# A change to a kernel

A Trainium2 kernel in raw Bass. Each change is traced through the code before it is run; then its result is given, and at the end why.

## The inputs

The reference program's inputs, by name, type and shape:

~~~text
x: float32 [32, 128, 128]
ctx_2048: float32 [32, 128, 256]
L0_attn_attn_mask: int32 [2, 256]
L0_attn_W_q: float32 [16, 128, 64]
L0_attn_W_k: float32 [16, 128, 64]
L0_attn_W_v: float32 [16, 128, 64]
L0_attn_W_o: float32 [16, 64, 128]
L0_attn_b_q: float32 [16, 64]
L0_attn_b_k: float32 [16, 64]
L0_attn_b_v: float32 [16, 64]
L0_attn_b_o: float32 [128]
L0_attn_ln_w: float32 [128]
L0_attn_ln_b: float32 [128]
L0_xattn_w_qkv: float32 [384, 128]
L0_xattn_w_proj: float32 [128, 128]
L0_xattn_b_proj: float32 [128]
L0_ffn_gate_w: float32 [8, 128]
L0_ffn_gate_proj_w: float32 [8, 256, 128]
L0_ffn_up_proj_w: float32 [8, 256, 128]
L0_ffn_down_proj_w: float32 [8, 128, 256]
~~~

## The kernel

This version passes the check below. Parts that the changes do not touch are left out, as marked.

~~~python
from contextlib import ExitStack
import concourse.bass as bass
from concourse import mybir
F32 = mybir.dt.float32
BF16 = mybir.dt.bfloat16
F16 = mybir.dt.float16
U32 = mybir.dt.uint32
I32 = mybir.dt.int32
ALU = mybir.AluOpType
ACT = mybir.ActivationFunctionType
AX_X = mybir.AxisListType.X
P = 128
NB = 32
D = 128
H = 16
E1 = 64
PAIRS = H // 2
G1 = 4
HPG = H // G1
E2 = D // H
G2 = 8
KEYS2 = 2 * P
NE = 8
HID = 256
HT = HID // P
TOPK = 2
TOKENS = NB * P
CAPACITY = int(1.25 * TOKENS / NE)
CB = 4
NC = NB // CB
EPS = 1e-5
X1_SCALE = 16.0
NORM_SCALE = 256.0
W_SCALE = 256.0
H_SCALE = 16.0
MASKED = -3.0e38
VGAP = 32
VPAD = VGAP - E2
def head2(n):
    return 4 * (n % 4) + n // 4
PT_ON_VECTOR = (6,)
SCORE_BANKS2 = (0, 1, 5, 0, 1, 5, 0, 1)
def peel(body, b, steps):
    body(b, b % 2, lambda k: 0 <= b + k < NB, steps)
def run_batches(eng, first, last, body, steps, after={}):
    for b in range(first, 3):
        peel(body, b, steps)
        if b in after:
            after[b]()
    with eng.Fori(3, NB - 3, 2) as i:
        body(i, 1, lambda k: True, steps)
        body(i + 1, 0, lambda k: True, steps)
    for b in range(NB - 3, last):
        peel(body, b, steps)
def run_joined(self_attention, cross_attention):
    for b, ahead in ((NB - 2, -2), (NB - 1, -1)):
        for g in range(G1):
            peel(self_attention, b, (g,))
            peel(cross_attention, ahead, (2 * g, 2 * g + 1))
    peel(self_attention, NB, range(G1))
def back(b, parity, g, k, n):
    off, unit = divmod(g - k, n)
    return off, unit, (parity + off) % 2
def build(nc, x, ctx, W_q, W_k, W_v, W_o, b_q, b_k, b_v, b_o, ln_w, ln_b, w_qkv, w_proj, b_proj,
          gate_w, gate_proj_w, up_proj_w, down_proj_w, out):
    es = ExitStack()
    with es:
        def sb(name, shape, dt=F32):
            return es.enter_context(nc.sbuf_tensor(name, shape, dt))
        def sem(name):
            return es.enter_context(nc.semaphore(name))
# ... lines 72 to 74 left out
        xnT_hi = sb("xnT_hi", [P, NB, P], F16)
        xnT_lo = sb("xnT_lo", [P, NB, P], F16)
        ident = sb("ident", [P, P])
        ident_b = sb("ident_b", [P, P], BF16)
        ident_h = sb("ident_h", [P, P], F16)
        causal = sb("causal", [P, HPG, P], BF16)
        neg_half = sb("neg_half", [P, 1])
# ... lines 82 to 91 left out
        bq = sb("bq", [P, PAIRS])
        bk = sb("bk", [P, PAIRS])
        bv = sb("bv", [P, PAIRS])
        bo = sb("bo", [P, D])
        bp = sb("bp", [P, D])
        raw_b = sb("raw_b", [PAIRS, 3, P])
# ... lines 98 to 109 left out
        qz = sb("qz", [P, 2, PAIRS, 2, P])
        kT = sb("kT", [P, 2, PAIRS, P])
        v1 = sb("v1", [P, 2, H * E1])
        probs = sb("probs", [P, 4, 512])
        probsT = sb("probsT", [P, 4, 512])
        zT = sb("zT", [P, PAIRS, P])
        nmax = sb("nmax", [P, 8, 4])
# ... lines 117 to 162 left out
        ps = [es.enter_context(nc.psum_tensor(f"ps{i}", [P, 512], F32)) for i in range(8)]
# ... lines 164 to 169 left out
        a_bn = sem("a_bn"); a_mv = sem("a_mv"); a_ve = sem("a_ve"); a_rstd = sem("a_rstd")
        a_z = sem("a_z"); a_bo = sem("a_bo"); a_xn = sem("a_xn")
        a_xT = sem("a_xT"); a_xTe = sem("a_xTe"); a_xhi = sem("a_xhi"); a_xlo = sem("a_xlo"); a_fill = sem("a_fill"); a_evq = sem("a_evq"); a_evv = sem("a_evv")
        a_s = sem("a_s"); a_max = sem("a_max"); a_exp = sem("a_exp"); a_rinv = sem("a_rinv")
        a_norm = sem("a_norm"); a_pT = sem("a_pT"); a_pTe = sem("a_pTe")
        a_zz = sem("a_zz"); a_ze = sem("a_ze"); a_o = sem("a_o"); a_res = sem("a_res")
        b_bn = sem("b_bn"); b_mv = sem("b_mv"); b_ve = sem("b_ve"); b_rstd = sem("b_rstd")
# ... lines 177 to 193 left out
        def bcast(ap, n):
            return ap.unsqueeze(2).to_broadcast([ap.shape[0], ap.shape[1], n])
        @block.sync
        def _(sp):
            xr = x.rearrange("b t d -> t b d")
            sp.dma_start(x_all[:, 0:4, :], xr[:, 0:4, :]).then_inc(ld_x0, 16)
            for dst, src, loaded in ((wq, W_q, ld_w[0]), (wk, W_k, ld_w[1]), (wv, W_v, ld_w[2])):
                sp.dma_start(dst[:, :, :], src.rearrange("h d e -> d h e")).then_inc(loaded, 16)
            for a in range(2):
                wo_r = W_o.rearrange("(t a) e d -> a e t d", a=2)
                sp.dma_start(wo[64 * a:64 * a + 64, :, :], wo_r[a]).then_inc(ld_wo, 16)
            sp.dma_start(raw_s[:, 0:3, :], w_qkv.rearrange("(c p) d -> p c d", p=P)).then_inc(ld_s, 16)
            sp.dma_start(raw_s[:, 3, :], w_proj).then_inc(ld_s, 16)
            sp.dma_start(raw_s[0:NE, 4, :], gate_w).then_inc(ld_s, 16)
            sp.dma_start(x_all[:, 4:NB, :], xr[:, 4:NB, :]).then_inc(ld_x1, 16)
            def context(b, parity, valid, steps):
                if valid(1):
                    n, np_ = b + 1, (parity + 1) % 2
                    if valid(0):
                        sp.wait_ge(ld_ctx, 16 * n)
                    if valid(-1):
                        sp.wait_ge(b_keys4, n - 1)
                        sp.wait_ge(b_vc, n - 1)
                    sp.dma_start(ctx_row[:, np_, :], ctx[n, :, :]).then_inc(ld_ctx, 16)
            run_batches(sp, -1, NB - 1, context, None)
            sp.wait_ge(a_zz, G1 * NB)
            sp.dma_start(raw_gu[:, 0:16, :], gate_proj_w.rearrange("e (c p) d -> p (e c) d", p=P)).then_inc(ld_raw, 16)
            sp.dma_start(raw_gu[:, 16:32, :], up_proj_w.rearrange("e (c p) d -> p (e c) d", p=P)).then_inc(ld_raw, 16)
            sp.dma_start(raw_d.rearrange("p (e c) h -> p e (c h)", c=HT),
                         down_proj_w.rearrange("e d h -> d e h")).then_inc(ld_raw, 16)
            for c in range(1):
                sp.wait_ge(f_acc, NE)
                sp.dma_start(out_r[:, 0:CB, :], x_all[:, 0:CB, :]).then_inc(stored, 16)
            with sp.Fori(1, NC) as c:
                sp.wait_ge(f_acc, NE * c + NE)
                sp.dma_start(out_r[:, bass.ds(CB * c, CB), :], x_all[:, bass.ds(CB * c, CB), :]).then_inc(stored, 16)
            sp.wait_ge(stored, 16 * NC)
        @block.gpsimd
        def _(pool):
# ... lines 233 to 247 left out
            nc.gpsimd.affine_select(out=upto[:, :], in_=upto[:, :], compare_op=ALU.is_ge, fill=0.0, base=0,
                                    pattern=[[1, P]], channel_multiplier=-1).then_inc(c_sel, 1)
            pool.wait_ge(c_sel, 5)
            nc.gpsimd.tensor_copy(rev[:, :], rev_i[:, :]).then_inc(c_sel, 1)
            nc.gpsimd.affine_select(out=hmask[:, :, :], in_=hmask[:, :, :], compare_op=ALU.is_ge, fill=0.0, base=E2 - 1,
                                    pattern=[[32, 4], [E2, 4]], channel_multiplier=-1).then_inc(c_sel, 1)
            nc.gpsimd.tensor_copy(ident_b[:, :], ident[:, :]).then_inc(c_sel, 1)
            nc.gpsimd.tensor_copy(ident_h[:, :], ident[:, :]).then_inc(c_sel, 1)
            def self_attention(b, parity, valid, steps):
                for g in steps:
                    if g == 3 and valid(2):
                        n = b + 2
                        pool.wait_ge(a_xTe, n + 1)
                        if valid(1):
                            pool.wait_ge(a_fill, 6 * b + 12)
                        pool.sem_inc(alone)
                        nc.gpsimd.tensor_copy(xT_hi[:, :], xT[:, :]).then_inc(a_xhi, 1)
                        pool.wait_ge(a_xhi, n + 1)
                        nc.gpsimd.tensor_tensor(xT_lo[:, :], xT[:, :], xT_hi[:, :], ALU.subtract).then_inc(a_xlo, 1)
                    off, u, _ = back(b, parity, g, 1, G1)
                    if valid(off):
                        t = G1 * (b + off) + u
                        pool.wait_ge(a_rinv, t + 1)
                        pr = probs[:, u, :].rearrange("p (h k) -> p h k", h=HPG)
                        nc.gpsimd.tensor_tensor(pr, pr, bcast(rinv[:, u, :], P), ALU.mult).then_inc(a_norm, 1)
                    if valid(2):
                        n = b + 2
                        if g < 2:
                            pool.wait_ge(a_mv, 2 * n + g + 1)
                            pool.sem_inc(alone)
                            nc.gpsimd.tensor_scalar(ve[:, g:g + 1], mv[:, g, 1:2], EPS, None,
                                                    ALU.add).then_inc(a_ve, 1)
                            pool.wait_ge(a_ve, 2 * n + g + 1)
                            nc.gpsimd.tensor_tensor(rstd[:, g:g + 1], ve[:, g:g + 1], neg_half[:, :],
                                                    ALU.pow).then_inc(a_rstd, 1)
                    if valid(0) and g == 3:
                        if not valid(-1):
                            pool.wait_ge(bo_ready, 1)
                        pool.wait_ge(a_z, b + 1)
                        nc.gpsimd.tensor_tensor(x_all[:, b, :], x_all[:, b, :], bo[:, :], ALU.add).then_inc(a_bo, 1)
# ... lines 288 to 340 left out
            def prepare():
                nc.gpsimd.memset(vm[:, :, :, :], 0.0).then_inc(zeroed_v, 1)
                pool.wait_ge(zeroed_v, 1)
                pool.wait_ge(ld_bo, 32)
# ... lines 345 to 352 left out
            def experts(c, first):
                for e in range(NE):
                    t = NE * c + e
                    pool.wait_ge(f_hi, HT * t + 1)
                    if not (first and e < 2):
                        pool.wait_ge(f_y, t - 1)
                    nc.gpsimd.tensor_tensor(h_lo[:, e % 2, 0, :], hT[:, 0, :], h_hi[:, e % 2, 0, :],
                                            ALU.subtract).then_inc(f_lo0, 1)
# ... lines 361 to 364 left out
        def _(act):
# ... lines 366 to 371 left out
            for i, w in enumerate((wq, wk, wv)):
                act.wait_ge(ld_w[i], 16)
                nc.scalar.activation(w1_hi[:, i, :, :], w[:, :, :], ACT.Copy, scale=W_SCALE).then_inc(w1_hi_done, 1)
            def self_attention(b, parity, valid, steps):
                for g in steps:
                    off, u, _ = back(b, parity, g, 3, G1)
                    if valid(off):
                        t = G1 * (b + off) + u
                        act.wait_ge(a_zz, t + 1)
                        if u == 0 and valid(off - 1):
                            act.wait_ge(a_o, b + off)
                        nc.scalar.copy(zT[:, 2 * u:2 * u + 2, :], ps[6][:, 0:2 * P]).then_inc(a_ze, 1)
                    off, u, _ = back(b, parity, g, 2, G1)
                    if valid(off):
                        t = G1 * (b + off) + u
                        act.wait_ge(a_pT, t + 1)
                        nc.scalar.copy(probsT[:, u % 2, :], ps[2 + u % 2][:, :]).then_inc(a_pTe, 1)
                    if valid(0):
                        t = G1 * b + g
                        act.wait_ge(a_max, t + 1)
                        for i in range(HPG):
                            last = nc.scalar.activation(probs[:, g, i * P:(i + 1) * P],
                                                        ps[g % 2][:, i * P:(i + 1) * P], ACT.Exp,
                                                        bias=nmax[:, g, i:i + 1],
                                                        accum_out=rsum[:, g, i:i + 1])
                        last.then_inc(a_exp, 1)
                    if g == 2 and valid(1):
                        n, np_ = b + 1, (parity + 1) % 2
                        for half in range(2):
                            act.wait_ge(a_fill, 6 * n + 5 + half)
                            nc.scalar.activation(v1[:, np_, 512 * half:512 * half + 512], ps[4 + half][:, :], ACT.Copy,
                                                 scale=1.0 / (X1_SCALE * W_SCALE)).then_inc(a_evv, 1)
            def cross_attention(b, parity, valid, steps):
                for g in steps:
                    off, u, _ = back(b, parity, g, 2, G2)
                    if valid(off) and u not in PT_ON_VECTOR:
                        t = G2 * (b + off) + u
                        act.wait_ge(b_pT, t + 1)
                        nc.scalar.copy(probsT[:, u % 4, :], ps[2 + u % 2][:, :]).then_inc(b_pTa, 1)
                    if valid(0):
                        t = G2 * b + g
                        act.wait_ge(b_max, t + 1)
                        for i in range(2):
                            last = nc.scalar.activation(probs[:, g % 4, i * KEYS2:(i + 1) * KEYS2],
                                                        ps[SCORE_BANKS2[g]][:, i * KEYS2:(i + 1) * KEYS2], ACT.Exp,
                                                        bias=nmax[:, g, i:i + 1],
                                                        accum_out=rsum2[:, parity, 2 * g + i:2 * g + i + 1])
                        last.then_inc(b_exp, 1)
                    if valid(1):
                        n = b + 1
                        if g == 2:
                            act.wait_ge(b_fill, 3 * n + 2)
                            if valid(0):
                                act.wait_ge(b_pack, 3 * n)
                            nc.scalar.copy(q_hi[:, :, :], ps[4][:, :]).then_inc(b_hi, 1)
                        if g == 5:
                            act.wait_ge(b_fill, 3 * n + 3)
                            nc.scalar.copy(k_hi[:, :, :], ps[4][:, :]).then_inc(b_hi, 1)
# ... lines 430 to 441 left out
            def experts(c, first):
                for e in range(NE):
                    for i in range(HT):
                        n = HT * NE * c + HT * e + i
                        act.wait_ge(f_gu, n + 1)
                        if not (first and e == 0):
                            act.wait_ge(f_h, n - 1)
                        nc.scalar.activation(silu[:, i, :], ps[i][:, :], ACT.Silu,
                                             scale=1.0 / (NORM_SCALE * W_SCALE)).then_inc(f_s, 1)
                    for i in range(HT):
                        n = HT * NE * c + HT * e + i
                        act.wait_ge(f_h, n + 1)
                        if not (first and e < 2):
                            act.wait_ge(f_y, NE * c + e - 1)
                        nc.scalar.copy(h_hi[:, e % 2, i, :], hT[:, i, :]).then_inc(f_hi, 1)
            experts(0, True)
            with act.Fori(1, NC) as c:
                experts(c, False)
        @block.vector
        def _(dve):
            dve.wait_ge(ln_T, 1)
            nc.vector.tensor_scalar(lnwb[:, :], ps[1][:, 0:2], X1_SCALE, None, ALU.mult).then_inc(ln_ready, 1)
            dve.wait_ge(ln_ready, 1)
            def self_attention(b, parity, valid, steps):
                for g in steps:
                    if g == 3 and valid(2):
                        dve.wait_ge(a_xT, b + 3)
                        if valid(1):
                            dve.wait_ge(a_xlo, b + 2)
                        nc.vector.tensor_scalar(xT[:, :], ps[7][:, 0:P], lnwb[:, 0:1], lnwb[:, 1:2],
                                                ALU.mult, ALU.add).then_inc(a_xTe, 1)
                    if valid(0):
                        t = G1 * b + g
                        dve.wait_ge(a_s, t + 1)
                        nc.vector.reduce_max(nmax[:, g, :], ps[g % 2][:, :].rearrange("p (h k) -> p h k", h=HPG),
                                             AX_X, negate=True).then_inc(a_max, 1)
                    off, u, _ = back(b, parity, g, 1, G1)
                    if valid(off):
                        t = G1 * (b + off) + u
                        dve.wait_ge(a_exp, t + 1)
                        nc.vector.reciprocal(rinv[:, u, :], rsum[:, u, :]).then_inc(a_rinv, 1)
                    if valid(1) and g < 2:
                        n, np_ = b + 1, (parity + 1) % 2
                        for half in range(2):
                            dve.wait_ge(a_fill, 6 * n + 2 * g + half + 1)
                            tiles = ps[4 + half][:, :].rearrange("p (t q) -> p t q", t=4)
                            own = slice(4 * half, 4 * half + 4)
                            if g == 0:
                                for a in range(2):
                                    r = slice(64 * a, 64 * a + 64)
                                    last = nc.vector.scalar_tensor_tensor(
                                        out=qz[r, np_, own, a, :], in0=tiles[r],
                                        scalar=E1 ** -0.5 / (X1_SCALE * W_SCALE), in1=bcast(bq[r, own], P),
                                        op0=ALU.mult, op1=ALU.add)
                            else:
                                last = nc.vector.scalar_tensor_tensor(
                                    out=kT[:, np_, own, :], in0=tiles, scalar=1.0 / (X1_SCALE * W_SCALE),
                                    in1=bcast(bk[:, own], P), op0=ALU.mult, op1=ALU.add)
                            last.then_inc(a_evq, 1)
                    if valid(2):
                        n = b + 2
                        if g == 0:
# ... lines 504 to 518 left out
                        if g == 2:
                            dve.wait_ge(a_rstd, 2 * n + 2)
                            nc.vector.tensor_scalar(xn[:, :], zln[:, :], mv[:, 1, 0:1], rstd[:, 1:2],
                                                    ALU.subtract, ALU.mult).then_inc(a_xn, 1)
                    if g == 3 and valid(-1):
                        n = b - 1
                        dve.wait_ge(a_o, n + 1)
                        dve.wait_ge(a_bo, n + 1)
                        nc.vector.tensor_tensor(x_all[:, n, :], ps[7][:, P:2 * P], x_all[:, n, :],
                                                ALU.add).then_inc(a_res, 1)
            def prepare():
                nc.vector.memset(qz[:, :, :, :, :], 0.0).then_inc(zeroed_q, 1)
                dve.wait_ge(b1_T, 1)
                nc.vector.tensor_scalar(bq[:, :], ps[1][:, 0:PAIRS], E1 ** -0.5, None, ALU.mult)
                nc.vector.tensor_copy(bk[:, :], ps[1][:, PAIRS:2 * PAIRS])
                nc.vector.tensor_copy(bv[:, :], ps[1][:, 2 * PAIRS:3 * PAIRS]).then_inc(b1_ready, 1)
                dve.wait_ge(b1_ready, 1)
                dve.wait_ge(zeroed_q, 1)
                for i, w in enumerate((wq, wk, wv)):
                    dve.wait_ge(w1_hi_done, i + 1)
                    nc.vector.scalar_tensor_tensor(out=w1_lo[:, i, :, :], in0=w[:, :, :], scalar=W_SCALE,
                                                   in1=w1_hi[:, i, :, :], op0=ALU.mult,
                                                   op1=ALU.subtract).then_inc(w1_split, 1)
            def prepare_cross():
                nc.vector.tensor_copy(bv_wide.rearrange("p (t q) -> p t q", t=PAIRS),
                                      bcast(bv[:, :], P)).then_inc(bv_spread, 1)
                dve.wait_ge(raw_T, 1)
                nc.vector.tensor_copy(wqkvT[:, :, :], ps[3][:, 0:3 * P]).then_inc(raw_ev, 1)
                nc.vector.tensor_copy(wprojT[:, :], ps[3][:, 3 * P:4 * P]).then_inc(raw_ev, 1)
                dve.wait_ge(raw_ev, 2)
                for dst, i, f in ((wqR, 0, E2 ** -0.5), (wkR, 1, 1.0)):
                    for q4 in range(4):
                        nc.vector.tensor_scalar(dst[:, q4, :, :], wqkvT[:, i, 32 * q4:32 * q4 + 32].unsqueeze(1)
                                                .to_broadcast([P, 4, 32]), f, None, ALU.mult).then_inc(rep_ready, 1)
                dve.wait_ge(bvo, 1)
                dve.wait_ge(ld_bo, 32)
                nc.vector.tensor_scalar(gateT[:, :], ps[6][:, P:P + NE], 1.0 / NORM_SCALE, None,
                                        ALU.mult).then_inc(raw_ev, 1)
                nc.vector.tensor_tensor(bo[:, :], ps[6][:, 0:P], bo[:, :], ALU.add).then_inc(bo_ready, 1)
                nc.vector.memset(low_q[0:64, :], 0.0)
                nc.vector.memset(low_q[64:P, :], -1.0).then_inc(zeroed, 1)
                for a in range(4):
                    last = nc.vector.memset(low_k[32 * a:32 * a + 32, :], -float(a % 2))
                last.then_inc(zeroed, 1)
                dve.wait_ge(c_sel, 9)
                nc.vector.reduce_sum(jmask[:, :], hmask[:, :, :].rearrange("p a j -> p j a"), AX_X).then_inc(zeroed, 1)
                dve.wait_ge(zeroed, 3)
                dve.wait_ge(zeroed_v, 1)
            def pack(dst, hi, bank, low):
                return nc.vector.scalar_tensor_tensor(out=dst, in0=hi, scalar=low[:, :], in1=bank,
                                                      op0=ALU.mult, op1=ALU.add)
            def cross_attention(b, parity, valid, steps):
                n, np_ = b + 1, (parity + 1) % 2
                quads = ps[4][:, :].rearrange("p (g q) -> p g q", g=4)
                for g in steps:
# ... lines 574 to 643 left out
                    if g == 7 and valid(-1):
                        dve.wait_ge(d_rstd, b)
                        nc.vector.tensor_scalar(xn3[:, :], x_all[:, b - 1, :], mv[:, 3, 0:1], rstd[:, 3:4],
                                                ALU.subtract, ALU.mult).then_inc(d_xn, 1)
            dve.wait_ge(ld_x0, 16)
            run_batches(dve, -2, NB - 2, self_attention, range(G1), {-2: prepare, -1: prepare_cross})
            dve.wait_ge(a_res, NB - 3)
            run_joined(self_attention, cross_attention)
            dve.wait_ge(a_res, NB)
            run_batches(dve, 0, NB + 2, cross_attention, range(G2))
            dve.wait_ge(d_lge, NB)
            r_count = [0]
            def then(ins):
                r_count[0] += 1
                ins.then_inc(r_step, 1)
                dve.wait_ge(r_step, r_count[0])
            def over_e(ap):
                return ap.unsqueeze(2).to_broadcast([P, NB, NE])
# ... lines 662 to 714 left out
            def experts(c, first):
                for e in range(NE):
                    t = NE * c + e
                    for i in range(HT):
                        dve.wait_ge(f_s, HT * t + i + 1)
                        if not (first and e == 0):
                            dve.wait_ge((f_lo0, f_lo1)[i], t)
                        nc.vector.scalar_tensor_tensor(out=hT[:, i, :], in0=ps[2 + i][:, :],
                                                       scalar=H_SCALE / (NORM_SCALE * W_SCALE), in1=silu[:, i, :],
                                                       op0=ALU.mult, op1=ALU.mult).then_inc(f_h, 1)
                    dve.wait_ge(f_hi, HT * t + HT)
                    nc.vector.tensor_tensor(h_lo[:, e % 2, 1, :], hT[:, 1, :], h_hi[:, e % 2, 1, :],
                                            ALU.subtract).then_inc(f_lo1, 1)
                    if e > 0:
                        add_up(c, e - 1, not (first and e == 1))
                    elif not first:
                        add_up(c - 1, NE - 1, True)
# ... lines 732 to 736 left out
        def _(pe):
            def mm(o, l, r, start=True, stop=True, **kw):
                return nc.tensor.matmul(o, l, r, start=start, stop=stop, **kw)
            def self_attention(b, parity, valid, steps):
                for g in steps:
                    if g == 3 and valid(2):
                        pe.wait_ge(a_xn, b + 3)
                        if valid(-2):
                            pe.wait_ge(a_res, b - 1)
                        nc.tensor.transpose(ps[7][:, 0:P], xn[:, :], ident[:, :]).then_inc(a_xT, 1)
                    if g == 2 and valid(0) and not valid(-1):
                        pe.wait_ge(raw_ev, 3)
                        pe.wait_ge(rep_ready, 8)
                        pe.wait_ge(bo_ready, 1)
                    if valid(0):
                        t = G1 * b + g
                        if g == 0:
                            pe.wait_ge(a_evq, 4 * b + 4)
                        if g >= 2 or valid(-1):
                            pe.wait_ge(a_exp, t - 1)
                        bank = ps[g % 2]
                        mm(bank[:, :], ident_b[:, :], causal[:, :, :].rearrange("p h k -> p (h k)"), True, False)
                        for i in range(HPG):
                            h = HPG * g + i
                            last = mm(bank[:, i * P:(i + 1) * P], qz[:, parity, h // 2, h % 2, :],
                                      kT[:, parity, h // 2, :], False, i == HPG - 1)
                        last.then_inc(a_s, 1)
                    off, u, par = back(b, parity, g, 3, G1)
                    if valid(off):
                        t = G1 * (b + off) + u
                        pe.wait_ge(a_pTe, t + 1)
                        if u == 0:
                            pe.wait_ge(a_evv, 2 * (b + off) + 2)
                        if u > 0 or valid(off - 1):
                            pe.wait_ge(a_ze, t)
                        for i in range(HPG):
                            h = HPG * u + i
                            a = h % 2
                            last = mm(ps[6][64 * a:64 * a + 64, (i // 2) * P:(i // 2 + 1) * P],
                                      v1[:, par, h * E1:(h + 1) * E1], probsT[:, u % 2, i * P:(i + 1) * P])
                        last.then_inc(a_zz, 1)
                    off, u, par = back(b, parity, g, 2, G1)
                    if valid(off):
                        t = G1 * (b + off) + u
                        pe.wait_ge(a_norm, t + 1)
                        if u >= 2 or valid(off - 1):
                            pe.wait_ge(a_pTe, t - 1)
                        for i in range(HPG):
                            last = nc.tensor.transpose(ps[2 + u % 2][:, i * P:(i + 1) * P],
                                                       probs[:, u, i * P:(i + 1) * P], ident[:, :])
                        last.then_inc(a_pT, 1)
                    if g == 3 and valid(-1):
                        n = b - 1
                        pe.wait_ge(a_ze, G1 * n + G1)
                        if valid(2):
                            pe.wait_ge(a_xTe, b + 3)
                        if not valid(0):
                            pe.wait_ge(b_vve, 1)
                        for i in range(PAIRS):
                            last = mm(ps[7][:, P:2 * P], zT[:, i, :], wo[:, i, :], i == 0, i == PAIRS - 1)
                        last.then_inc(a_o, 1)
                    if valid(1) and g < 3:
# ... lines 799 to 801 left out
                        if g == 0:
                            pe.wait_ge(a_xlo, n + 1)
                        for half in range(2):
                            if g == 0 and valid(0):
                                pe.wait_ge(a_evv, 2 * n + half - 1)
                            if g > 0:
                                pe.wait_ge(a_evq, 4 * n + 2 * g + half - 1)
                            parts = ((w1_hi, xT_hi), (w1_hi, xT_lo), (w1_lo, xT_hi))
                            if g < 2:
                                for i in range(4):
                                    pair = 4 * half + i
                                    for k, (w, xs) in enumerate(parts):
                                        last = mm(ps[4 + half][:, i * P:(i + 1) * P],
                                                  w[:, g, 2 * pair:2 * pair + 2, :].rearrange("p h e -> p (h e)"),
                                                  xs[:, :], k == 0, k == 2)
                            else:
                                for k, (w, xs) in enumerate(parts):
                                    last = mm(ps[4 + half][:, :], xs[:, :],
                                              w[:, g, 8 * half:8 * half + 8, :].rearrange("p h e -> p (h e)"),
                                              k == 0, k == 2)
                            last.then_inc(a_fill, 1)
            def prepare():
                pe.wait_ge(ld_b, 48)
                pe.wait_ge(ln_ready, 1)
                for i in range(3):
                    last = nc.tensor.transpose(ps[1][:, PAIRS * i:PAIRS * (i + 1)], raw_b[:, i, :],
                                               ident[0:PAIRS, 0:PAIRS])
                last.then_inc(b1_T, 1)
            def prepare_cross():
                pe.wait_ge(ld_s, 16 * 3)
                for i in range(4):
                    last = nc.tensor.transpose(ps[3][:, i * P:(i + 1) * P], raw_s[:, i, :], ident[:, :])
                last.then_inc(raw_T, 1)
                nc.tensor.transpose(ps[6][:, P:P + NE], raw_s[0:NE, 4, :], ident[0:NE, 0:NE]).then_inc(raw_T, 1)
                pe.wait_ge(bv_spread, 1)
                pe.wait_ge(ld_wo, 32)
                for i in range(PAIRS):
                    last = mm(ps[6][:, 0:P], bv_wide[:, i * P:(i + 1) * P], wo[:, i, :], i == 0, i == PAIRS - 1)
                last.then_inc(bvo, 1)
            def wait_pT(row, u):
                of_vector = len([k for k in PT_ON_VECTOR if k <= u])
                if u in PT_ON_VECTOR:
                    pe.wait_ge(b_pTv, len(PT_ON_VECTOR) * row + of_vector)
                else:
                    pe.wait_ge(b_pTa, (G2 - len(PT_ON_VECTOR)) * row + u + 1 - of_vector)
            def cross_attention(b, parity, valid, steps):
                n = b + 1
                for g in steps:
# ... lines 850 to 917 left out
                    if g == 0 and valid(1):
                        pe.wait_ge(b_keys4, n + 1)
                        if valid(0):
                            pe.wait_ge(b_pack, 3 * n)
                        else:
                            pe.wait_ge(a_evv, 2 * NB)
                        for q4 in range(4):
                            last = mm(ps[4][:, q4 * P:(q4 + 1) * P],
                                      keys4[:, q4, :, :, :].rearrange("p a l c -> p (a l c)"), ident_h[:, :])
# ... lines 927 to 935 left out
                    if g == 6 and valid(1):
                        if valid(-1):
                            pe.wait_ge(b_res, b)
                        else:
                            pe.wait_ge(a_res, NB - 1)
                        mm(ps[7][:, 0:P], xT2[:, :], wqkvT[:, 2, :]).then_inc(b_vv, 1)
            pe.wait_ge(c_sel, 9)
            pe.wait_ge(ld_ln, 32)
            nc.tensor.transpose(ps[1][:, 0:2], raw_ln[:, :], ident[0:2, 0:2]).then_inc(ln_T, 1)
            run_batches(pe, -2, NB - 2, self_attention, range(G1), {-2: prepare, -1: prepare_cross})
            run_joined(self_attention, cross_attention)
            pe.wait_ge(a_res, NB)
            pe.wait_ge(a_ze, G1 * NB)
            run_batches(pe, 0, NB + 2, cross_attention, range(G2))
            pe.wait_ge(ld_raw, 48)
            pe.wait_ge(d_lge, NB)
            for i in range(3 * NE * HT // 4):
# ... lines 953 to 978 left out
            def experts(c, first):
                own = slice(0, CB) if first else bass.ds(CB * c, CB)
                rows_hi = xnT_hi[:, own, :].rearrange("p b t -> p (b t)")
                rows_lo = xnT_lo[:, own, :].rearrange("p b t -> p (b t)")
                for e in range(NE):
                    for i in range(HT):
                        if not (first and e == 0):
                            pe.wait_ge(f_h, HT * NE * c + HT * e + i - 1)
                        w = HT * e + i
                        for j in range(2):
                            mm(ps[2 * j + i][:, :], w_hi[j][:, w, :], rows_hi, True, False)
                            mm(ps[2 * j + i][:, :], w_hi[j][:, w, :], rows_lo, False, False)
                            last = mm(ps[2 * j + i][:, :], w_lo[j][:, w, :], rows_hi, False, True)
                        last.then_inc(f_gu, 1)
                    if e > 0:
                        down(c, e - 1, not (first and e < 3))
                    elif not first:
                        down(c - 1, NE - 1, True)
# ... lines 997 to 1000 left out
_INS = ["x", "ctx_2048", "L0_attn_W_q", "L0_attn_W_k", "L0_attn_W_v", "L0_attn_W_o", "L0_attn_b_q", "L0_attn_b_k",
        "L0_attn_b_v", "L0_attn_b_o", "L0_attn_ln_w", "L0_attn_ln_b", "L0_xattn_w_qkv", "L0_xattn_w_proj",
        "L0_xattn_b_proj", "L0_ffn_gate_w", "L0_ffn_gate_proj_w", "L0_ffn_up_proj_w", "L0_ffn_down_proj_w"]
def kernel(**inputs):
# ... lines 1005 to 1009 left out
    for name in _INS:
        a = np.ascontiguousarray(inputs[name])
        arrays[f"in_{name}"] = a
        args.append(nc.dram_tensor(f"in_{name}", a.shape, mybir.dt.from_np(a.dtype), kind="ExternalInput").ap())
    args.append(nc.dram_tensor("out_x", (NB, P, D), F32, kind="ExternalOutput").ap())
# ... lines 1015 to 1017 left out
~~~

## The check

Each version is built for the chip and then run in the instruction-level simulator with its race detector on. The run must end, and the outputs must be finite and agree with the reference within bounds. A version can fail by a data race, a semaphore race, a deadlock, NaN or inf, wrong values, a read of memory that it has not written, or a refusal by the build. The simulator fills memory that was never written with NaN and refuses most reads of bytes that still belong to an earlier tile.

## Change 1, to the kernel above

~~~diff
--- before.py
+++ after.py
@@ -39,6 +39,7 @@
 def head2(n):
     return 4 * (n % 4) + n // 4
 PT_ON_VECTOR = (6,)
+FILL_BANKS1 = (4, 5, 1)
 SCORE_BANKS2 = (0, 1, 5, 0, 1, 5, 0, 1)
 def peel(body, b, steps):
     body(b, b % 2, lambda k: 0 <= b + k < NB, steps)
@@ -58,6 +59,7 @@
             peel(self_attention, b, (g,))
             peel(cross_attention, ahead, (2 * g, 2 * g + 1))
     peel(self_attention, NB, range(G1))
+    peel(self_attention, NB + 1, range(G1))
 def back(b, parity, g, k, n):
     off, unit = divmod(g - k, n)
     return off, unit, (parity + off) % 2
@@ -75,7 +77,6 @@
         xnT_hi = sb("xnT_hi", [P, NB, P], F16)
         xnT_lo = sb("xnT_lo", [P, NB, P], F16)
         ident = sb("ident", [P, P])
-        ident_b = sb("ident_b", [P, P], BF16)
         ident_h = sb("ident_h", [P, P], F16)
         causal = sb("causal", [P, HPG, P], BF16)
         neg_half = sb("neg_half", [P, 1])
@@ -170,7 +171,7 @@
         a_bn = sem("a_bn"); a_mv = sem("a_mv"); a_ve = sem("a_ve"); a_rstd = sem("a_rstd")
         a_z = sem("a_z"); a_bo = sem("a_bo"); a_xn = sem("a_xn")
         a_xT = sem("a_xT"); a_xTe = sem("a_xTe"); a_xhi = sem("a_xhi"); a_xlo = sem("a_xlo"); a_fill = sem("a_fill"); a_evq = sem("a_evq"); a_evv = sem("a_evv")
-        a_s = sem("a_s"); a_max = sem("a_max"); a_exp = sem("a_exp"); a_rinv = sem("a_rinv")
+        a_s = sem("a_s"); a_masked = sem("a_masked"); a_max = sem("a_max"); a_exp = sem("a_exp"); a_rinv = sem("a_rinv")
         a_norm = sem("a_norm"); a_pT = sem("a_pT"); a_pTe = sem("a_pTe")
         a_zz = sem("a_zz"); a_ze = sem("a_ze"); a_o = sem("a_o"); a_res = sem("a_res")
         b_bn = sem("b_bn"); b_mv = sem("b_mv"); b_ve = sem("b_ve"); b_rstd = sem("b_rstd")
@@ -251,7 +252,6 @@
             nc.gpsimd.tensor_copy(rev[:, :], rev_i[:, :]).then_inc(c_sel, 1)
             nc.gpsimd.affine_select(out=hmask[:, :, :], in_=hmask[:, :, :], compare_op=ALU.is_ge, fill=0.0, base=E2 - 1,
                                     pattern=[[32, 4], [E2, 4]], channel_multiplier=-1).then_inc(c_sel, 1)
-            nc.gpsimd.tensor_copy(ident_b[:, :], ident[:, :]).then_inc(c_sel, 1)
             nc.gpsimd.tensor_copy(ident_h[:, :], ident[:, :]).then_inc(c_sel, 1)
             def self_attention(b, parity, valid, steps):
                 for g in steps:
@@ -377,29 +377,29 @@
                     off, u, _ = back(b, parity, g, 3, G1)
                     if valid(off):
                         t = G1 * (b + off) + u
+                        act.wait_ge(a_pT, t + 1)
+                        nc.scalar.copy(probsT[:, u, :], ps[2 + u % 2][:, :]).then_inc(a_pTe, 1)
+                    off, u, _ = back(b, parity, g, 5, G1)
+                    if valid(off):
+                        t = G1 * (b + off) + u
                         act.wait_ge(a_zz, t + 1)
                         if u == 0 and valid(off - 1):
                             act.wait_ge(a_o, b + off)
                         nc.scalar.copy(zT[:, 2 * u:2 * u + 2, :], ps[6][:, 0:2 * P]).then_inc(a_ze, 1)
-                    off, u, _ = back(b, parity, g, 2, G1)
-                    if valid(off):
-                        t = G1 * (b + off) + u
-                        act.wait_ge(a_pT, t + 1)
-                        nc.scalar.copy(probsT[:, u % 2, :], ps[2 + u % 2][:, :]).then_inc(a_pTe, 1)
                     if valid(0):
                         t = G1 * b + g
                         act.wait_ge(a_max, t + 1)
                         for i in range(HPG):
                             last = nc.scalar.activation(probs[:, g, i * P:(i + 1) * P],
-                                                        ps[g % 2][:, i * P:(i + 1) * P], ACT.Exp,
+                                                        probs[:, g, i * P:(i + 1) * P], ACT.Exp,
                                                         bias=nmax[:, g, i:i + 1],
                                                         accum_out=rsum[:, g, i:i + 1])
                         last.then_inc(a_exp, 1)
-                    if g == 2 and valid(1):
+                    if g == 3 and valid(1):
                         n, np_ = b + 1, (parity + 1) % 2
                         for half in range(2):
                             act.wait_ge(a_fill, 6 * n + 5 + half)
-                            nc.scalar.activation(v1[:, np_, 512 * half:512 * half + 512], ps[4 + half][:, :], ACT.Copy,
+                            nc.scalar.activation(v1[:, np_, 512 * half:512 * half + 512], ps[FILL_BANKS1[(4 + half) % 3]][:, :], ACT.Copy,
                                                  scale=1.0 / (X1_SCALE * W_SCALE)).then_inc(a_evv, 1)
             def cross_attention(b, parity, valid, steps):
                 for g in steps:
@@ -459,9 +459,29 @@
                 experts(c, False)
         @block.vector
         def _(dve):
+            nc.vector.memset(qz[:, :, :, :, :], 0.0).then_inc(zeroed_q, 1)
+            dve.wait_ge(c_sel, 8)
             dve.wait_ge(ln_T, 1)
             nc.vector.tensor_scalar(lnwb[:, :], ps[1][:, 0:2], X1_SCALE, None, ALU.mult).then_inc(ln_ready, 1)
             dve.wait_ge(ln_ready, 1)
+            def take_projection(b, parity, g, half):
+                n, np_ = b + 1, (parity + 1) % 2
+                fill = 2 * (g - 1) + half
+                dve.wait_ge(a_fill, 6 * n + fill + 1)
+                tiles = ps[FILL_BANKS1[fill % 3]][:, :].rearrange("p (t q) -> p t q", t=4)
+                own = slice(4 * half, 4 * half + 4)
+                if g == 1:
+                    for a in range(2):
+                        r = slice(64 * a, 64 * a + 64)
+                        last = nc.vector.scalar_tensor_tensor(
+                            out=qz[r, np_, own, a, :], in0=tiles[r],
+                            scalar=E1 ** -0.5 / (X1_SCALE * W_SCALE), in1=bcast(bq[r, own], P),
+                            op0=ALU.mult, op1=ALU.add)
+                else:
+                    last = nc.vector.scalar_tensor_tensor(
+                        out=kT[:, np_, own, :], in0=tiles, scalar=1.0 / (X1_SCALE * W_SCALE),
+                        in1=bcast(bk[:, own], P), op0=ALU.mult, op1=ALU.add)
+                last.then_inc(a_evq, 1)
             def self_attention(b, parity, valid, steps):
                 for g in steps:
                     if g == 3 and valid(2):
@@ -470,34 +490,24 @@
                             dve.wait_ge(a_xlo, b + 2)
                         nc.vector.tensor_scalar(xT[:, :], ps[7][:, 0:P], lnwb[:, 0:1], lnwb[:, 1:2],
                                                 ALU.mult, ALU.add).then_inc(a_xTe, 1)
+                    if valid(1) and g in (1, 2):
+                        take_projection(b, parity, g, 0)
                     if valid(0):
                         t = G1 * b + g
                         dve.wait_ge(a_s, t + 1)
-                        nc.vector.reduce_max(nmax[:, g, :], ps[g % 2][:, :].rearrange("p (h k) -> p h k", h=HPG),
+                        nc.vector.tensor_tensor(probs[:, g, :], ps[0][:, :],
+                                                causal[:, :, :].rearrange("p h k -> p (h k)"),
+                                                ALU.add).then_inc(a_masked, 1)
+                        dve.wait_ge(a_masked, t + 1)
+                        nc.vector.reduce_max(nmax[:, g, :], probs[:, g, :].rearrange("p (h k) -> p h k", h=HPG),
                                              AX_X, negate=True).then_inc(a_max, 1)
                     off, u, _ = back(b, parity, g, 1, G1)
                     if valid(off):
                         t = G1 * (b + off) + u
                         dve.wait_ge(a_exp, t + 1)
                         nc.vector.reciprocal(rinv[:, u, :], rsum[:, u, :]).then_inc(a_rinv, 1)
-                    if valid(1) and g < 2:
-                        n, np_ = b + 1, (parity + 1) % 2
-                        for half in range(2):
-                            dve.wait_ge(a_fill, 6 * n + 2 * g + half + 1)
-                            tiles = ps[4 + half][:, :].rearrange("p (t q) -> p t q", t=4)
-                            own = slice(4 * half, 4 * half + 4)
-                            if g == 0:
-                                for a in range(2):
-                                    r = slice(64 * a, 64 * a + 64)
-                                    last = nc.vector.scalar_tensor_tensor(
-                                        out=qz[r, np_, own, a, :], in0=tiles[r],
-                                        scalar=E1 ** -0.5 / (X1_SCALE * W_SCALE), in1=bcast(bq[r, own], P),
-                                        op0=ALU.mult, op1=ALU.add)
-                            else:
-                                last = nc.vector.scalar_tensor_tensor(
-                                    out=kT[:, np_, own, :], in0=tiles, scalar=1.0 / (X1_SCALE * W_SCALE),
-                                    in1=bcast(bk[:, own], P), op0=ALU.mult, op1=ALU.add)
-                            last.then_inc(a_evq, 1)
+                    if valid(1) and g in (1, 2):
+                        take_projection(b, parity, g, 1)
                     if valid(2):
                         n = b + 2
                         if g == 0:
@@ -520,18 +530,17 @@
                             dve.wait_ge(a_rstd, 2 * n + 2)
                             nc.vector.tensor_scalar(xn[:, :], zln[:, :], mv[:, 1, 0:1], rstd[:, 1:2],
                                                     ALU.subtract, ALU.mult).then_inc(a_xn, 1)
-                    if g == 3 and valid(-1):
-                        n = b - 1
+                    if g == 0 and valid(-2):
+                        n = b - 2
                         dve.wait_ge(a_o, n + 1)
                         dve.wait_ge(a_bo, n + 1)
                         nc.vector.tensor_tensor(x_all[:, n, :], ps[7][:, P:2 * P], x_all[:, n, :],
                                                 ALU.add).then_inc(a_res, 1)
             def prepare():
-                nc.vector.memset(qz[:, :, :, :, :], 0.0).then_inc(zeroed_q, 1)
                 dve.wait_ge(b1_T, 1)
-                nc.vector.tensor_scalar(bq[:, :], ps[1][:, 0:PAIRS], E1 ** -0.5, None, ALU.mult)
-                nc.vector.tensor_copy(bk[:, :], ps[1][:, PAIRS:2 * PAIRS])
-                nc.vector.tensor_copy(bv[:, :], ps[1][:, 2 * PAIRS:3 * PAIRS]).then_inc(b1_ready, 1)
+                nc.vector.tensor_scalar(bq[:, :], ps[2][:, 0:PAIRS], E1 ** -0.5, None, ALU.mult)
+                nc.vector.tensor_copy(bk[:, :], ps[2][:, PAIRS:2 * PAIRS])
+                nc.vector.tensor_copy(bv[:, :], ps[2][:, 2 * PAIRS:3 * PAIRS]).then_inc(b1_ready, 1)
                 dve.wait_ge(b1_ready, 1)
                 dve.wait_ge(zeroed_q, 1)
                 for i, w in enumerate((wq, wk, wv)):
@@ -560,7 +569,7 @@
                 for a in range(4):
                     last = nc.vector.memset(low_k[32 * a:32 * a + 32, :], -float(a % 2))
                 last.then_inc(zeroed, 1)
-                dve.wait_ge(c_sel, 9)
+                dve.wait_ge(c_sel, 8)
                 nc.vector.reduce_sum(jmask[:, :], hmask[:, :, :].rearrange("p a j -> p j a"), AX_X).then_inc(zeroed, 1)
                 dve.wait_ge(zeroed, 3)
                 dve.wait_ge(zeroed_v, 1)
@@ -647,7 +656,7 @@
                                                 ALU.subtract, ALU.mult).then_inc(d_xn, 1)
             dve.wait_ge(ld_x0, 16)
             run_batches(dve, -2, NB - 2, self_attention, range(G1), {-2: prepare, -1: prepare_cross})
-            dve.wait_ge(a_res, NB - 3)
+            dve.wait_ge(a_res, NB - 4)
             run_joined(self_attention, cross_attention)
             dve.wait_ge(a_res, NB)
             run_batches(dve, 0, NB + 2, cross_attention, range(G2))
@@ -744,6 +753,16 @@
                         if valid(-2):
                             pe.wait_ge(a_res, b - 1)
                         nc.tensor.transpose(ps[7][:, 0:P], xn[:, :], ident[:, :]).then_inc(a_xT, 1)
+                    off, u, par = back(b, parity, g, 3, G1)
+                    if valid(off):
+                        t = G1 * (b + off) + u
+                        pe.wait_ge(a_norm, t + 1)
+                        if u >= 2 or valid(off - 1):
+                            pe.wait_ge(a_pTe, t - 1)
+                        for i in range(HPG):
+                            last = nc.tensor.transpose(ps[2 + u % 2][:, i * P:(i + 1) * P],
+                                                       probs[:, u, i * P:(i + 1) * P], ident[:, :])
+                        last.then_inc(a_pT, 1)
                     if g == 2 and valid(0) and not valid(-1):
                         pe.wait_ge(raw_ev, 3)
                         pe.wait_ge(rep_ready, 8)
@@ -752,16 +771,15 @@
                         t = G1 * b + g
                         if g == 0:
                             pe.wait_ge(a_evq, 4 * b + 4)
-                        if g >= 2 or valid(-1):
-                            pe.wait_ge(a_exp, t - 1)
-                        bank = ps[g % 2]
-                        mm(bank[:, :], ident_b[:, :], causal[:, :, :].rearrange("p h k -> p (h k)"), True, False)
+                        if g > 0 or valid(-1):
+                            pe.wait_ge(a_masked, t)
+                        bank = ps[0]
                         for i in range(HPG):
                             h = HPG * g + i
                             last = mm(bank[:, i * P:(i + 1) * P], qz[:, parity, h // 2, h % 2, :],
-                                      kT[:, parity, h // 2, :], False, i == HPG - 1)
+                                      kT[:, parity, h // 2, :])
                         last.then_inc(a_s, 1)
-                    off, u, par = back(b, parity, g, 3, G1)
+                    off, u, par = back(b, parity, g, 4, G1)
                     if valid(off):
                         t = G1 * (b + off) + u
                         pe.wait_ge(a_pTe, t + 1)
@@ -773,23 +791,15 @@
                             h = HPG * u + i
                             a = h % 2
                             last = mm(ps[6][64 * a:64 * a + 64, (i // 2) * P:(i // 2 + 1) * P],
-                                      v1[:, par, h * E1:(h + 1) * E1], probsT[:, u % 2, i * P:(i + 1) * P])
+                                      v1[:, par, h * E1:(h + 1) * E1], probsT[:, u, i * P:(i + 1) * P])
                         last.then_inc(a_zz, 1)
-                    off, u, par = back(b, parity, g, 2, G1)
-                    if valid(off):
-                        t = G1 * (b + off) + u
-                        pe.wait_ge(a_norm, t + 1)
-                        if u >= 2 or valid(off - 1):
-                            pe.wait_ge(a_pTe, t - 1)
-                        for i in range(HPG):
-                            last = nc.tensor.transpose(ps[2 + u % 2][:, i * P:(i + 1) * P],
-                                                       probs[:, u, i * P:(i + 1) * P], ident[:, :])
-                        last.then_inc(a_pT, 1)
-                    if g == 3 and valid(-1):
-                        n = b - 1
+                    if g == 0 and valid(-2):
+                        n = b - 2
                         pe.wait_ge(a_ze, G1 * n + G1)
-                        if valid(2):
-                            pe.wait_ge(a_xTe, b + 3)
+                        if valid(1):
+                            pe.wait_ge(a_xTe, b + 2)
+                        elif valid(-3):
+                            pe.wait_ge(a_res, n)
                         if not valid(0):
                             pe.wait_ge(b_vve, 1)
                         for i in range(PAIRS):
@@ -802,21 +812,25 @@
                         if g == 0:
                             pe.wait_ge(a_xlo, n + 1)
                         for half in range(2):
-                            if g == 0 and valid(0):
-                                pe.wait_ge(a_evv, 2 * n + half - 1)
-                            if g > 0:
-                                pe.wait_ge(a_evq, 4 * n + 2 * g + half - 1)
+                            fill = 2 * g + half
+                            bank = ps[FILL_BANKS1[fill % 3]]
+                            if fill == 0 and valid(0):
+                                pe.wait_ge(a_evq, 4 * n)
+                            elif fill < 3 and valid(0):
+                                pe.wait_ge(a_evv, 2 * n + fill - 2)
+                            elif fill >= 3:
+                                pe.wait_ge(a_evq, 4 * n + fill - 2)
                             parts = ((w1_hi, xT_hi), (w1_hi, xT_lo), (w1_lo, xT_hi))
                             if g < 2:
                                 for i in range(4):
                                     pair = 4 * half + i
                                     for k, (w, xs) in enumerate(parts):
-                                        last = mm(ps[4 + half][:, i * P:(i + 1) * P],
+                                        last = mm(bank[:, i * P:(i + 1) * P],
                                                   w[:, g, 2 * pair:2 * pair + 2, :].rearrange("p h e -> p (h e)"),
                                                   xs[:, :], k == 0, k == 2)
                             else:
                                 for k, (w, xs) in enumerate(parts):
-                                    last = mm(ps[4 + half][:, :], xs[:, :],
+                                    last = mm(bank[:, :], xs[:, :],
                                               w[:, g, 8 * half:8 * half + 8, :].rearrange("p h e -> p (h e)"),
                                               k == 0, k == 2)
                             last.then_inc(a_fill, 1)
@@ -824,7 +838,7 @@
                 pe.wait_ge(ld_b, 48)
                 pe.wait_ge(ln_ready, 1)
                 for i in range(3):
-                    last = nc.tensor.transpose(ps[1][:, PAIRS * i:PAIRS * (i + 1)], raw_b[:, i, :],
+                    last = nc.tensor.transpose(ps[2][:, PAIRS * i:PAIRS * (i + 1)], raw_b[:, i, :],
                                                ident[0:PAIRS, 0:PAIRS])
                 last.then_inc(b1_T, 1)
             def prepare_cross():
@@ -920,7 +934,7 @@
                         if valid(0):
                             pe.wait_ge(b_pack, 3 * n)
                         else:
-                            pe.wait_ge(a_evv, 2 * NB)
+                            pe.wait_ge(a_evq, 4 * NB)
                         for q4 in range(4):
                             last = mm(ps[4][:, q4 * P:(q4 + 1) * P],
                                       keys4[:, q4, :, :, :].rearrange("p a l c -> p (a l c)"), ident_h[:, :])
@@ -937,15 +951,17 @@
                         if valid(-1):
                             pe.wait_ge(b_res, b)
                         else:
-                            pe.wait_ge(a_res, NB - 1)
+                            pe.wait_ge(a_res, NB - 2)
                         mm(ps[7][:, 0:P], xT2[:, :], wqkvT[:, 2, :]).then_inc(b_vv, 1)
-            pe.wait_ge(c_sel, 9)
+            pe.wait_ge(c_sel, 8)
             pe.wait_ge(ld_ln, 32)
             nc.tensor.transpose(ps[1][:, 0:2], raw_ln[:, :], ident[0:2, 0:2]).then_inc(ln_T, 1)
             run_batches(pe, -2, NB - 2, self_attention, range(G1), {-2: prepare, -1: prepare_cross})
             run_joined(self_attention, cross_attention)
             pe.wait_ge(a_res, NB)
             pe.wait_ge(a_ze, G1 * NB)
+            pe.wait_ge(a_masked, G1 * NB)
+            pe.wait_ge(a_evv, 2 * NB)
             run_batches(pe, 0, NB + 2, cross_attention, range(G2))
             pe.wait_ge(ld_raw, 48)
             pe.wait_ge(d_lge, NB)
~~~

### Trace

1. The hunks in order.
- `FILL_BANKS1 = (4, 5, 1)` is added: fills 0..5 of the self-attention projections go to banks 4,5,1,4,5,1.
- `run_joined` gains `peel(self_attention, NB + 1, ...)`.
- `ident_b` and its copy go. The c_sel total falls from 9 to 8 and the waits follow.
- Semaphore `a_masked` is new.
- ACT: the probsT copy moves from distance 2 to 3 and uses slot `u`. The zT copy moves from distance 3 to 5. Exp reads `probs` in place. The v1 evacuation moves from g == 2 to g == 3 and reads banks 5 and 1.
- DVE: the `qz` memset and a c_sel wait come first. `take_projection` serves g = 1, 2. The mask is added from `ps[0]` into `probs`, then reduce_max. The residual moves from g == 3 (n = b-1) to g == 0 (n = b-2). Bias reads use `ps[2]`. The joined wait is NB-4.
- PE: pT moves to distance 3 and ahead of the scores. Scores use `ps[0]` only, without the mask matmul. zz moves to distance 4. The output projection moves to g == 0, n = b-2. Fill waits are rewritten, as are four waits around the cross-attention part.

2. Startup. PE waits c_sel 8, transposes into bank 1 and raises ln_T. DVE reads `ps[1][:, 0:2]` and raises ln_ready, and PE's `prepare` waits ln_ready. The bias transposes go to `ps[2]` and DVE reads `ps[2]` after b1_T. The first use of bank 1 as a fill follows in b = -1, after ln_ready. One removed Pool increment matches 9 becoming 8. `causal` is now read by DVE, after `dve.wait_ge(c_sel, 8)`. Nothing stale here.

3. Score path. PE writes `ps[0]` for t after `a_masked >= t`, so the mask add of t-1 has read it. Each of the four matmuls has default start=True on its own 128 columns and is complete in itself, so clearing the bank's bits harms none of them. DVE writes `probs[:, g, :]` for (b, g) after `a_s >= t+1`. Could the pT transpose of (b-1, g) still be reading that slot? With distance 3 it is issued at step 4b+g-1, before S(b, g) on PE. The Trainium skill's TensorE page says that matmuls complete in program order, so a_s covers it. The max and the in-place Exp follow a_masked and a_max. The slot is written before it is read.

4. probsT. Slot `u` for t is rewritten after a_pT t+1. The reader zz(t-4) is issued at step t, while pT(t) is issued at step t+3, later on PE. Ordered.

5. Fill banks, b = 5, n = 6. Fill 0 (bank 4) waits a_evq 24, all four evacuations of batch 5. Fill 1 (bank 5) waits a_evv 11, and fill 2 (bank 1) waits a_evv 12: both v halves of batch 5. Fill 3 (bank 4) waits a_evq 25, fill 4 (bank 5) waits 26, fill 5 (bank 1) waits 27. DVE reaches 25 at the top of (5,1), 26 at its bottom, 27 at the top of (5,2). Does any of these wait on something behind itself? The top of (5,1) needs only a_fill 37, issued by PE in (5,0). The middle needs a_s, issued before the fills of that step. No cycle shows, and each bank's last reader is waited for.

6. Output projection. At (b,0), n = b-2 needs a_ze 4n+4. ACT's distance-5 copy at (b,0) has divmod(-5,4) = (-2,3), which is batch b-2, u = 3. Its a_zz comes from PE at (b-1,3). So it can proceed. zT slot u = 0 is rewritten at (b,1) after a_o >= b-1, which PE raises at (b,0). The last one, n = NB-1, falls in the new peel NB+1. On bank 7, b = NB has n = 30, waits `a_res` 30 and b_vve; b = NB+1 waits a_res 31. The cross wait a_res NB-2 = 30 is met by b = 31, n = 29. DVE enters the joined part with a_res up to n = 27, count 28 = NB-4. These agree. Parts of cross_attention are left out, so its other bank uses are not judged.

7. v1, which has two slots. Writer: ACT at g == 3 with valid(1), `v1[:, np_, 512 * half:...]`, np_ = (b+1)%2. Reader: PE zz, `v1[:, par, h * E1:(h + 1) * E1]`, par from `back(b, parity, g, 4, G1)`. For g = 3, divmod(-1,4) = (-1,3): batch b-1, u = 3, par = (b-1)%2. That is the same slot as np_. Heads 12..15 are columns 768..1023, inside half 1. So at step (b,3) PE reads the columns that ACT overwrites in that same step.

8. Is the write held until that read is done? Take b = 1: the reader is t = 3 in slot 0 and the writer stores batch 2 in slot 0. ACT's half-1 write waits `act.wait_ge(a_fill, 6 * n + 5 + half)`, 18. Fill 5 of n = 2 is issued by PE in step (1,2), before zz(0,3) in step (1,3). The wait says nothing about that zz.

9. Might an earlier ACT wait cover it? ACT's order in (1,3) is: a_pT 5 for t = 4; then `act.wait_ge(a_zz, t + 1)` at distance 5, divmod(-2,4) = (-1,2), t = 2, so a_zz >= 3; then a_max 8 for Exp; then a_fill. a_zz 3 is zz(0,2), not zz(0,3), which raises a_zz to 4. PE's order in (1,3) is xT transpose, pT(t=4), S(t=7), then `pe.wait_ge(a_ze, t)` = 3, then zz(t=3). a_max 8 comes from DVE after a_s 8, which precedes zz(t=3). DVE's waits at the head of that step, a_xT 4 and a_xlo 3, come from the transpose at the head of (1,3) and from earlier Pool work. None is downstream of zz(t=3).

10. Does the opposite direction order them, with the read first by necessity? PE issues zz(t=3) after a_ze 3, an ACT copy that stands before the Exps and the v1 write. From there ACT runs the Exps and the write, while PE runs zz, with no edge between. ACT first waits for a_zz 4 at (2,0), after the write. The old code had zz(b-1,3) at step (b,2) and ACT waited for it in (b,2) just ahead of the v1 write. The move to distances 4 and 5, with the write delayed by only one step, loses that edge. The ACT body here is printed whole, and a hidden PE wait before the fills could not depend on a later PE instruction.

11. The remaining v1 readers: zz(0,0..2) are covered by a_zz 3, and half 0 holds heads 0..7, read by u = 0, 1. Only half 1 against u = 3 is open. It recurs for each b from 1 to NB-2. In time the four Exps probably put the write after the read, so the values may well be right, yet the accesses are unordered.

12. Forecast: no deadlock, refusal or unwritten read is found in the printed lines. The fault present on every schedule is the write-after-read on `v1` slot 0, columns 768..1023, between ACT's evacuation for batch 2 and PE's zz of batch 0, u = 3. The race detector should report a data race at b = 1.

Verdict before the run: it fails with a data race (chance of passing: 4 in 100).

### Result

The version failed with a data race.

~~~text
RaceCondition: Single-core race (core 0)
WRITE(v1) without proper synchronization with prior op READ(v1) which is PE instruction #248, but this WRITE is only synchronized with PE instructions through #247.
Prior Instruction I-4140 :  PE Matmult wait:S[a_ze]>=3 out=[dt.float32@ps6_set:[[512, 64], [1, 128]]] in=[dt.float32@probsT_set+1536:[[2048, 128], [1, 128]], dt.float32@v1_set+768:[[2048, 128], [1, 64]]] start_tensor_calc=True stop_tensor_calc=True tile_size=(128, 64) tile_position=(0, 0) 
Current Instruction I-956 : ACT Activation wait:S[a_fill]>=18 out=[dt.float32@v1_set+512:[[2048, 128], [1, 512]]] in=[dt.float32@ps1_set:[[512, 128], [1, 512]], 0, 0.000244140625, 0] func=ActivationFunctionType.Copy  update:S[a_evv]++1
~~~

## Why change 1 failed

Another version passed the same check. Against the failing version:

~~~diff
--- before.py
+++ after.py
@@ -397,6 +397,8 @@
                         last.then_inc(a_exp, 1)
                     if g == 3 and valid(1):
                         n, np_ = b + 1, (parity + 1) % 2
+                        if valid(-1):
+                            act.wait_ge(a_zz, G1 * b)
                         for half in range(2):
                             act.wait_ge(a_fill, 6 * n + 5 + half)
                             nc.scalar.activation(v1[:, np_, 512 * half:512 * half + 512], ps[FILL_BANKS1[(4 + half) % 3]][:, :], ACT.Copy,
~~~

The message names the pair: PE instruction #248, I-4140, reads v1, and ACT instruction I-956 writes it. I-4140 waits `a_ze` >= 3 and reads at v1 offset 768. That is head 12, the first matmul of t = 3, slot 0. I-956 waits `a_fill` >= 18 and writes 512 columns from 512 of slot 0, which is v half 1 of batch 2.

Both fall in step (1,3). Zz for batch 0, u = 3 moved to distance 4, and the v1 write moved to `g == 3`, so PE issues the eighteenth fill in (1,2), ahead of that matmul. ACT's latest `a_zz` wait before the write is 3, at distance 5, but t = 3 raises the semaphore to 4. ACT waits for 4 at (2,0), after the write. In the passing kernel zz for t = 3 ran at (1,2), and `act.wait_ge(a_zz, t + 1)` with t = 3 stood before the v1 write.

The rule comes from the message: the write must be synchronised with the prior read. The repair's `act.wait_ge(a_zz, G1 * b)` is 4 at b = 1 and sits before both halves, so it cures the race. The guard `valid(-1)` skips only b = -1 and b = 0, whose slots no earlier batch has read. The Trainium skill's architecture page calls unsynchronised access by two engines a real hazard, so a chip could be harmed. Whether timing would hide it there was not run.

The trace in hindsight. The forecast was right. Steps 7 to 10 decided it: same slot for `np_` and `par`, columns 768..1023, `a_fill` 18 issued before zz for t = 3, and ACT holding `a_zz` at 3. The message prints offset 768, `a_ze` >= 3 and `a_fill` >= 18, as the trace did. The cycle question in step 5 was closed on printed lines, and the repaired version's pass supports it. Step 6 left unjudged the bank uses in the unprinted part of cross_attention; the pass settles those for the simulator. No second fault was named.

To carry over. When a pipeline's reader and its evacuating writer are moved over a two-slot buffer, compare the last read of the slot with the highest count of the reader's semaphore that the writer's engine has waited for before the write.
